# A change to a kernel

A Trainium2 kernel in Tile for eight cores. Each change is traced through the code before it is run; then its result is given, and at the end why.

## The inputs

From the reference program:

~~~python
kernel_name = 'mk_metaformer_d1_conv_nchw2048_r4_c02cf1'
_drawn_inputs = setup_float32
def setup_float32(seed: int=0):
    np.random.seed(seed)
    _w = jnp.asarray
    def _rec_inputs():
        import jax
        import jax.numpy as jnp
        _gk = jax.random.key(0)
        x = -0.0002221 + 1 * jax.random.normal(jax.random.fold_in(_gk, 1), (16, 512, 24, 8), jnp.float32)
        return x
    x = _rec_inputs()
    def _L0_conv_setup():
        import jax, jax.numpy as jnp
        from jax import lax
        import numpy as np
        B, C, H, W = (16, 512, 24, 8)
        CR = C // 8
        key = jax.random.key(0)
        k1, k2, k3, k4 = jax.random.split(key, 4)
        x = jax.random.normal(k1, (B, C, H, W), dtype=jnp.float32)
        fc1_w = jax.random.normal(k2, (CR, C), dtype=jnp.float32) * (1.0 / np.sqrt(C))
        fc2_w = jax.random.normal(k3, (C, CR), dtype=jnp.float32) * (1.0 / np.sqrt(CR))
        sa_w = jax.random.normal(k4, (1, 2, 7, 7), dtype=jnp.float32) * 0.1
        return {'x': x, 'fc1_w': fc1_w, 'fc2_w': fc2_w, 'sa_w': sa_w}
    _L0_conv_all = _L0_conv_setup()
    _L0_conv_in = {k: v for k, v in _L0_conv_all.items() if k in ('fc1_w', 'fc2_w', 'sa_w')}
    del _L0_conv_all
    def _L0_ffn_setup():
        import jax, jax.numpy as jnp
        import numpy as np
        EPS = 1e-05
        def _bitlinear(x, w):
            rms = jax.lax.rsqrt(jnp.maximum(jnp.mean(w * w), EPS))
            w_quant = jnp.clip(jnp.round(w * rms), -1.0, 1.0) / rms
            w_quant = jax.lax.stop_gradient(w_quant - w) + w
            scale = 127.0 / jnp.maximum(jnp.max(jnp.abs(x), axis=-1, keepdims=True), EPS)
            x_quant = jnp.clip(jnp.round(x * scale), -128.0, 127.0) / scale
            x_quant = jax.lax.stop_gradient(x_quant - x) + x
            return jnp.einsum('bsd,fd->bsf', x_quant, w_quant)
        key = jax.random.key(0)
        k1, k2, k3 = jax.random.split(key, 3)
        n_embd, d_ff = (512, 2048)
        B, S = (4, 512)
        x = jax.random.normal(k1, (B, S, n_embd), dtype=jnp.float32)
        w1 = jax.random.normal(k2, (d_ff, n_embd), dtype=jnp.float32) * 0.02
        w2 = jax.random.normal(k3, (n_embd, d_ff), dtype=jnp.float32) * 0.02
        return {'x': x, 'w1': w1, 'w2': w2}
    _L0_ffn_all = _L0_ffn_setup()
    _L0_ffn_in = {k: v for k, v in _L0_ffn_all.items() if k in ('w1', 'w2')}
    del _L0_ffn_all
    return {'x': x, 'L0_conv_fc1_w': _L0_conv_in['fc1_w'], 'L0_conv_fc2_w': _L0_conv_in['fc2_w'], 'L0_conv_sa_w': _L0_conv_in['sa_w'], 'L0_ffn_w1': _L0_ffn_in['w1'], 'L0_ffn_w2': _L0_ffn_in['w2']}
def setup_float32(seed=0):
    import zlib
    import numpy as np
    out = dict(_drawn_inputs(seed))
    spreads = {}
    factors = {}
    for name, (base, spread) in spreads.items():
        noise = np.random.default_rng([zlib.crc32(name.encode()), seed]).standard_normal(out[name].shape)
        drawn = base * np.exp(spread * noise) if base else spread * noise
        out[name] = jnp.asarray(drawn.astype(out[name].dtype))
    for name, factor in factors.items():
        out[name] = (out[name] * factor).astype(out[name].dtype)
    return out
def setup_inputs():
    return {k: jnp.asarray(v).astype(jnp.bfloat16) for k, v in setup_float32(0).items()}
~~~

## The kernel

This version passes the check below.

~~~python
import concourse.bass as bass
from concourse import mybir
from concourse.libnrt import (
    PhysicalAddress,
    get_dma_mask_from_physical,
    logical_to_physical_core_id,
)
from concourse.masks import make_identity
F32 = mybir.dt.float32
BF = mybir.dt.bfloat16
FP16 = mybir.dt.float16
ALU = mybir.AluOpType
ACT = mybir.ActivationFunctionType
AX = mybir.AxisListType
MAGIC = 1536.0
MESH = ("core_a", "core_b", "hbm")
PIECES = {0: [(0, 0, 128), (1, 0, 64)], 1: [(1, 64, 128), (2, 0, 128)]}
def input_shard_spec():
    return {
        "x": (MESH, None, None, None),
        "L0_ffn_w1": (MESH, None),
        "L0_ffn_w2": (None, MESH),
    }
def kernel(tc, ins, outs):
    nc = tc.nc
    x, fc1, fc2, saw = ins["x"], ins["L0_conv_fc1_w"], ins["L0_conv_fc2_w"], ins["L0_conv_sa_w"]
    w1, w2 = ins["L0_ffn_w1"], ins["L0_ffn_w2"]
    out = outs[0]
    V, S, T, G, SY = nc.vector, nc.scalar, nc.tensor, nc.gpsimd, nc.sync
    ET = mybir.EngineType
    with (
        tc.sbuf_pool(name="const", bufs=1) as cp,
        tc.tile_pool(name="dram", bufs=1, space=bass.MemoryType.DRAM) as dp,
        tc.psum_pool(name="ps", bufs=1) as pp,
    ):
        def psA(shape, dt, name):
            return pp.tile(shape, dt, tag="A", bufs=4, name=name)
        def psT(shape, dt, name):
            return pp.tile(shape, dt, tag="T", bufs=2, name=name)
        def psM(shape, dt, name):
            return pp.tile(shape, dt, tag="M", bufs=2, name=name)
        def sb(shape, dt, name):
            return cp.tile(shape, dt, name=name, tag=name, bufs=1)
        sumall = [sb([1, 8, 2], F32, f"sumall{k}") for k in range(2)]
        w1all = [sb([128, 8, 4, 128], BF, f"w1all{i}") for i in range(2)]
        w2all = sb([128, 8, 2, 512], BF, "w2all")
        gath = [[sb([128, 4, 384], BF, f"gath{k}{d}") for d in range(2)] for k in range(4)]
        xs = sb([128, 2, 4, 192], BF, "xs")
        xv = x.rearrange("b (p j) h w -> p b j (h w)", j=4)
        w1r = sb([128, 2, 512], BF, "w1r")
        w2r = sb([128, 4, 256], BF, "w2r")
        fc1r = sb([64, 512], BF, "fc1r")
        fc2r = sb([128, 4, 64], BF, "fc2r")
        pad = sb([47, 2, 15], BF, "pad")
        V.memset(pad[:], 0.0)
        SY.dma_start(out=xs[:, 0], in_=xv[:, 0])
        S.dma_start(out=xs[:, 1], in_=xv[:, 1])
        S.dma_start(out=pad[20:27, :, 4:11], in_=saw[0].rearrange("c h w -> h c w"))
        SY.dma_start(out=w1r[:], in_=w1.rearrange("(i p) c -> p i c", i=2))
        SY.dma_start(out=fc1r[:], in_=fc1[:, :])
        SY.dma_start(out=fc2r[:], in_=fc2.rearrange("(p j) r -> p j r", j=4))
        cc_cm = tc.collective(
            replica_groups=[list(range(8))],
            shared_outs=[*[t[:] for t in sumall], *[t[:] for t in w1all], w2all[:], *[g[:] for p in gath for g in p]], sems=13)
        cc = cc_cm.__enter__()
        ms_cm = tc.manual_schedule(engines={ET.PE, ET.DVE, ET.Activation, ET.Pool})
        ms_cm.__enter__()
        warm = sb([128, 1], F32, "warm")
        V.memset(warm[:], 0.0)
        S.activation(warm[:], warm[:], ACT.Gelu)
        idb = sb([128, 128], BF, "idb")
        make_identity(nc, idb[:])
        ones = sb([128, 128], F32, "ones")
        V.memset(ones[:], 1.0)
        nhalf = sb([128, 1], F32, "nhalf")
        V.memset(nhalf[:], -0.5)
        eps2 = sb([128, 1], F32, "eps2")
        V.memset(eps2[:], 1e-5)
        phalf = sb([128, 1], F32, "phalf")
        V.memset(phalf[:], 0.5)
        idh = sb([128, 128], FP16, "idh")
        make_identity(nc, idh[:])
        idf = sb([128, 128], F32, "idf")
        G.tensor_copy(idf[:], idb[:])
        rev = sb([96, 96], BF, "rev")
        G.memset(rev[:], 0.0)
        G.affine_select(out=rev[:], in_=rev[:], compare_op=ALU.not_equal, fill=1.0,
                        base=-95, pattern=[[1, 96]], channel_multiplier=1)
        sel = sb([128, 3, 2], BF, "sel")
        V.memset(sel[:], 0.0)
        V.memset(sel[:, 0, 0:1], 1.0)
        V.memset(sel[0:64, 1, 0:1], 1.0)
        V.memset(sel[64:128, 1, 1:2], 1.0)
        V.memset(sel[:, 2, 1:2], 1.0)
        pd = dp.tile([47, 30], BF, name="pd")
        SY.dma_start(out=pd[:], in_=pad[:].rearrange("p c w -> p (c w)"))
        traw = []
        for hf in range(2):
            t = sb([96, 720], BF, f"thalf{hf}")
            src = pd[0:1, 0:1]
            src = bass.AP(tensor=src.tensor, offset=src.offset + hf * 12 * 30, ap=[[30, 12], [1, 8], [1, 713]])
            SY.dma_start(out=t[:, 0:713], in_=src)
            traw.append(t)
        SY.dma_start(out=w2r[:], in_=w2.rearrange("(p j) f -> p j f", j=4))
        nxt = [sb([128, 512], BF, f"nxt{c}") for c in range(3)]
        xn = [sb([128, 512], BF, f"xn{c}") for c in range(3)]
        px, stt, mv, rs1 = {}, {}, {}, {}
        pT = [pp.tile([128, 4, n], BF, tag="A", bufs=4, name=f"xnT{n}") for n in (128, 256)]
        def x_transposes(c, psl, v):
            if c not in px:
                px[c] = (psA if c == 2 else psT)([128, 512], BF, "xp")
            for j in range(4):
                T.transpose(px[c][psl, j * 128:(j + 1) * 128], v[:, j, :], idb[:])
        def ln1_bn(c):
            st = stt[c] = sb([128, 6], F32, f"st{c}")
            V.bn_stats(st[:], px[c][:])
        def ln1_aggr(c):
            m = mv[c] = sb([128, 2], F32, f"mv{c}")
            V.bn_aggr(m[:], stt[c][:])
        def ln1_neg(c):
            S.activation(nxt[c][:], px[c][:], ACT.Identity, scale=-1.0, bias=mv[c][:, 0:1])
        def ln1_rs(c):
            m = mv[c]
            ve = sb([128, 1], F32, f"ve{c}")
            V.tensor_scalar(out=ve[:], in0=m[:, 1:2], scalar1=1e-6, scalar2=None, op0=ALU.add)
            rs1[c] = sb([128, 1], F32, f"rs{c}")
            G.tensor_tensor(out=rs1[c][:], in0=ve[:], in1=nhalf[:], op=ALU.pow)
        def ln1_apply(c):
            if c < 2:
                V.tensor_scalar(out=xn[c][:], in0=px[c][:], scalar1=mv[c][:, 0:1], scalar2=rs1[c][:],
                                op0=ALU.subtract, op1=ALU.mult)
            else:
                V.tensor_scalar(out=xn[c][:], in0=nxt[c][:], scalar1=rs1[c][:], scalar2=-1.0, op0=ALU.mult, op1=ALU.mult)
        def ln1_transposes(c):
            for j in range(4):
                T.transpose(pT[c > 0][:, j, max(c - 1, 0) * 128:max(c, 1) * 128], xn[c][:, j * 128:(j + 1) * 128], idb[:])
        ssum = sb([128, 4], F32, "ssum")
        mysum = sb([1, 2, 2], F32, "mysum")
        def sumsq(k, i, w):
            junk = sb([128, 512], BF, f"sqw{k}{i}")
            S.activation(junk[:], w, ACT.Square, accum_out=ssum[:, 2 * k + i:2 * k + i + 1])
        def send_sum(k):
            pm = psM([1, 2], F32, "pm_sum")
            T.matmul(pm[:], lhsT=ones[:, 0:1], rhs=ssum[:, 2 * k:2 * k + 2], start=True, stop=True)
            return pm
        def send_sum2(k, pm):
            S.copy(mysum[:, k, :], pm[:])
            inc = cc.remote_dma_broadcast_einops(sumall[k][:], mysum[:, k, :], remote_sem=cc.sems[k],
                                                 repeat="R p f -> S p R f")
            cc.wait_inc(cc.sems[k], inc, acquire=[sumall[k][:]])
        th = [sb([128, 1], F32, f"th{k}") for k in range(2)]
        th2 = [sb([128, 1], F32, f"th2{k}") for k in range(2)]
        def threshold(k):
            pm = psM([128, 16], F32, "pm_bc")
            T.matmul(pm[:], lhsT=ones[0:1, :], rhs=sumall[k][:].rearrange("o r k -> o (r k)"), start=True, stop=True)
            return pm
        ggs = [sb([128, 1], F32, f"gg{k}") for k in range(2)]
        def threshold2(k, pm, step):
            gg = ggs[k]
            if step == 0:
                V.tensor_reduce(gg[:], pm[:], axis=AX.X, op=ALU.add)
                return
            V.tensor_scalar(out=gg[:], in0=gg[:], scalar1=0.25 / (2048 * 512), scalar2=0.25e-5, op0=ALU.mult, op1=ALU.max)
            G.tensor_tensor(out=th[k][:], in0=gg[:], in1=phalf[:], op=ALU.pow)
        def rms_scale(k):
            G.tensor_scalar(out=th2[k][:], in0=th[k][:], scalar1=2.0, scalar2=0.0, op0=ALU.mult, op1=ALU.add)
        tern = {}
        def ternary_cmp(k, wt, name, fill=lambda n: None):
            sh = [128, 4, wt.shape[-1]] if k == 0 else list(wt.shape)
            pos = sb(sh, BF, f"wpos{name}")
            neg = sb(sh, BF, f"wneg{name}")
            tern[name] = (pos, neg, sb(sh, BF, f"wq{name}"))
            V.tensor_scalar(out=pos[:], in0=wt, scalar1=th[k][:], scalar2=None, op0=ALU.is_gt)
            fill(0)
            V.tensor_scalar(out=neg[:], in0=wt, scalar1=-1.0, scalar2=th[k][:], op0=ALU.mult, op1=ALU.is_gt)
            fill(1)
        def ternary_send(k, allt, sem, name):
            pos, neg, q = tern[name]
            (V if k else G).tensor_tensor(out=q[:], in0=pos[:], in1=neg[:], op=ALU.subtract)
            fl = allt[:].rearrange("p r a b -> p r (a b)")
            inc = cc.remote_dma_broadcast_einops(fl, q[:].rearrange("p a b -> p (a b)"),
                                                 remote_sem=sem, repeat="R p f -> S p R f")
            cc.wait_inc(sem, inc, acquire=[allt[:]])
        thalf = []
        def conv_compact(hf):
            if True:
                tcmp = sb([96, 2, 24, 8], BF, f"tcmp{hf}")
                G.tensor_copy(tcmp[:], traw[hf][:].rearrange("p (h c w) -> p c h w", c=2, w=15)[:, :, :, 0:8])
                thalf.append(tcmp[:].rearrange("p c h w -> p c (h w)"))
        tz = {}
        TZ = {"A": (0, 0, 0, 128, 0), "B": (0, 0, 128, 64, 0), "C": (1, 64, 0, 64, 64), "D": (1, 0, 64, 128, 64)}
        for name in "ABCD":
            tz[name] = sb([128, 2, 256], BF, f"tz{name}")
            V.memset(tz[name][:, :, 192 * (1 - TZ[name][0]):192 * (1 - TZ[name][0]) + 64], 0.0)
        def toeplitz(name):
            b, prow, t0, nt, c0 = TZ[name]
            pt = psT([128, 2, 192], BF, "tzp")
            for ch in range(2):
                for hf in range(2):
                    T.matmul(
                        pt[prow:prow + nt, ch, 96 * (1 - hf):96 * (1 - hf) + 96],
                        lhsT=thalf[hf][:, ch, t0:t0 + nt], rhs=rev[:], is_transpose=True)
            S.copy(tz[name][prow:prow + nt, :, c0:c0 + 192], pt[prow:prow + nt, :, :])
        x1 = [sb([128, 512], BF, f"x1_{c}") for c in range(3)]
        xc = [sb([128, 512], BF, f"xc{c}") for c in range(3)]
        avf = [sb([128, 1], F32, f"avf{c}") for c in range(3)]
        mean1 = [sb([128, 1], F32, f"mean1{c}") for c in range(3)]
        yy = [sb([128, 512], BF, f"yy_{c}") for c in range(3)]
        xnT = sb([128, 4, 384], BF, "xnT")
        pool = [sb([128, 4, 2], BF, f"pool{b}") for b in range(2)]
        hs = [sb([64, 1], BF, f"hs{b}") for b in range(2)]
        tca = [sb([128, 512], BF, f"tca{b}") for b in range(2)]
        cak2 = [sb([128, 4], BF, f"cak2{b}") for b in range(2)]
        ssb = [sb([128, 2, 2], BF, f"ssb{b}") for b in range(2)]
        tg = [sb([128, 2], F32, f"tg{b}") for b in range(2)]
        pca = {}
        def at_avg(b):
            pv = psM([128, 4], F32, "pm_avg")
            cs = [c for c, _, _ in PIECES[b]]
            for j in range(4):
                for n, c in enumerate(cs):
                    T.matmul(pv[:, j:j + 1], lhsT=xn[c][:, j * 128:(j + 1) * 128], rhs=sel[:, c, b:b + 1],
                             start=(n == 0), stop=(n == len(cs) - 1))
            S.mul(pool[b][:, :, 0], pv[:], 1.0 / 192.0)
        def at_xnT(b):
            for p, t0, t1 in (((0, 0, 128), (1, 128, 192)) if b == 0 else ((1, 192, 384),)):
                S.copy(xnT[:, :, t0:t1], pT[p][:, :, t0 - 128 * p:t1 - 128 * p])
        fold = sb([128, 4, 168], BF, "fold")
        def at_max_fold(b, step):
            o = b * 192
            if step == 0:
                V.tensor_tensor(out=fold[:, :, 0:96], in0=xnT[:, :, o:o + 96], in1=xnT[:, :, o + 96:o + 192], op=ALU.max)
            elif step == 1:
                V.tensor_tensor(out=fold[:, :, 96:144], in0=fold[:, :, 0:48], in1=fold[:, :, 48:96], op=ALU.max)
            elif step == 2:
                V.tensor_tensor(out=fold[:, :, 144:168], in0=fold[:, :, 96:120], in1=fold[:, :, 120:144], op=ALU.max)
            else:
                V.tensor_reduce(pool[b][:, :, 1], fold[:, :, 144:168], axis=AX.X, op=ALU.max)
        pmx = sb([128, 2, 4], BF, "pmx")
        def at_max0(part):
            V.tensor_reduce(pmx[:, part, :], pT[part][:, :, 0:128 - 64 * part], axis=AX.X, op=ALU.max)
        def at_max0_join():
            V.tensor_tensor(out=pool[0][:, :, 1], in0=pmx[:, 0, :], in1=pmx[:, 1, :], op=ALU.max)
        def at_fc1(b):
            ph = psM([64, 2], F32, "pm_h")
            for j in range(4):
                T.matmul(ph[:], lhsT=fc1T[:, j, :], rhs=pool[b][:, j, :], start=(j == 0), stop=(j == 3))
            return ph
        def at_relu(b, ph):
            hr = sb([64, 2], F32, f"hr{b}")
            with nc.allow_low_precision(reason="a sum of two values, rounded once for the matmul"):
                S.activation(hr[:], ph[:], ACT.Relu, accum_out=hs[b][:])
        def at_fc2(b):
            pc = pca[b] = psT([128, 512], F32, "pca")
            T.matmul(pc[:], lhsT=hs[b][:].to_broadcast([64, 128]), rhs=fc2T[:], start=True, stop=True)
            pk = psM([128, 4], F32, "pm_col")
            for j in range(4):
                T.matmul(pk[:, j:j + 1], lhsT=fc2T[:, j * 128:(j + 1) * 128], rhs=hs[b][:], start=True, stop=True)
            S.activation(tca[b][:], pc[:], ACT.Tanh, scale=0.5)
            cak = sb([128, 4], F32, f"cak{b}")
            S.activation(cak[:], pk[:], ACT.Tanh, scale=0.5)
            return cak
        def at_gain(b, cak):
            V.tensor_scalar(out=tca[b][:], in0=tca[b][:], scalar1=1.0, scalar2=None, op0=ALU.add)
            V.tensor_scalar(out=cak2[b][:], in0=cak[:], scalar1=0.5 / 512, scalar2=0.5 / 512, op0=ALU.mult, op1=ALU.add)
        def at_mean(b):
            psv = psM([128, 2], F32, "pm_sv")
            if b == 0:
                cols = [(0, 0, 128), (1, 128, 192)]
            else:
                cols = [(0, 128, 256), (1, 256, 384)]
            for n, k0, k1_ in cols:
                for j in range(4):
                    T.matmul(psv[0:k1_ - k0, n:n + 1], lhsT=xnT[:, j, k0:k1_], rhs=cak2[b][:, j:j + 1], start=(j == 0), stop=(j == 3))
            for n, k0, k1_ in cols:
                S.copy(ssb[b][0:k1_ - k0, 0, n:n + 1], psv[0:k1_ - k0, n:n + 1])
            for n, (c, p0, p1) in enumerate(PIECES[b]):
                S.copy(avf[c][p0:p1, :], psv[p0:p1, n:n + 1])
        def at_y(b):
            for n, (c, p0, p1) in enumerate(PIECES[b]):
                V.tensor_tensor_reduce(out=yy[c][p0:p1, :], in0=tca[b][p0:p1, :], in1=xn[c][p0:p1, :], scale=0.5,
                                       scalar=-3.0e38, op0=ALU.mult, op1=ALU.max,
                                       accum_out=ssb[b][p0:p1, 1, n:n + 1])
        def at_conv(b, n):
            pg = psM([128, 1], F32, "pm_g")
            k = 0
            for ch in range(2):
                for pn, (tn, (c, p0, p1)) in enumerate(zip("AB" if b == 0 else "CD", PIECES[b])):
                    T.matmul(pg[:], lhsT=tz[tn][p0:p1, ch, n * 128:(n + 1) * 128],
                             rhs=ssb[b][p0:p1, ch, pn:pn + 1], start=(k == 0), stop=(k == 3))
                    k += 1
            S.activation(tg[b][:, n:n + 1], pg[:], ACT.Tanh, scale=0.5)
        def at_gate(b, n):
            V.tensor_scalar(out=tg[b][:, n:n + 1], in0=tg[b][:, n:n + 1], scalar1=0.5, scalar2=0.5, op0=ALU.mult, op1=ALU.add)
        def at_center(b, n):
            c, p0, p1 = PIECES[b][n]
            V.tensor_scalar(out=yy[c][p0:p1, :], in0=yy[c][p0:p1, :], scalar1=avf[c][p0:p1, :], scalar2=None, op0=ALU.subtract)
        def at_out(b, n):
            c, p0, p1 = PIECES[b][n]
            V.scalar_tensor_tensor(out=xc[c][p0:p1, :], in0=yy[c][p0:p1, :], scalar=tg[b][p0:p1, n:n + 1],
                                   in1=nxt[c][p0:p1, :], op0=ALU.mult, op1=ALU.subtract)
        def at_res(b, n):
            c, p0, p1 = PIECES[b][n]
            G.tensor_scalar(out=mean1[c][p0:p1, :], in0=avf[c][p0:p1, :], scalar1=tg[b][p0:p1, n:n + 1],
                            scalar2=mv[c][p0:p1, 0:1], op0=ALU.mult, op1=ALU.add)
        def residual(c):
            G.tensor_scalar(out=x1[c][:], in0=xc[c][:], scalar1=mean1[c][:], scalar2=None, op0=ALU.add)
        w1v = [w[:].rearrange("p r j f -> p j r f") for w in w1all]
        q1T = [sb([128, 4, 128], BF, f"q1T{c}") for c in range(3)]
        q2T = [sb([128, 16, 128], BF, f"q2T{c}") for c in range(3)]
        k1 = [sb([128, 1], F32, f"k1{c}") for c in range(3)]
        hm = [sb([128, 8], F32, f"hm{c}") for c in range(3)]
        hmj = [sb([128, 4], F32, f"hmj{c}") for c in range(3)]
        k1a = [sb([128, 1], F32, f"k1a{c}") for c in range(3)]
        hh = [sb([128, 2048], BF, f"h{c}") for c in range(3)]
        def norm2(c, fill=lambda n: None):
            am = sb([128, 4], F32, f"am{c}")
            fill(1)
            V.tensor_reduce(am[:, 0:1], xc[c][:], axis=AX.X, op=ALU.max, apply_absolute_value=True)
            fill(2)
            V.tensor_scalar(out=am[:, 1:2], in0=am[:, 0:1], scalar1=1e-5 * (1e-5 ** 0.5), scalar2=1.0 / 127.0,
                            op0=ALU.max, op1=ALU.mult)
            fill(3)
            V.reciprocal(am[:, 2:3], am[:, 1:2])
            q1 = sb([128, 512], FP16, f"q1{c}")
            V.tensor_scalar(out=q1[:], in0=xc[c][:], scalar1=am[:, 2:3], scalar2=MAGIC, op0=ALU.mult, op1=ALU.add)
            return q1, am
        vsum = [sb([128, 2], F32, f"vs{c}") for c in range(3)]
        def norm2_sq(c):
            sqc = sb([128, 512], BF, f"sqc{c}")
            S.activation(sqc[:], xc[c][:], ACT.Square, accum_out=vsum[c][:, 0:1])
            S.activation(vsum[c][:, 1:2], vsum[c][:, 0:1], ACT.Identity, scale=1.0 / 512.0, bias=eps2[:])
        def norm2_rs(c, am):
            vs = vsum[c]
            G.tensor_tensor(out=k1a[c][:], in0=am[:, 1:2], in1=th2[0][:], op=ALU.mult)
            rs = sb([128, 1], F32, f"rs2{c}")
            G.tensor_tensor(out=rs[:], in0=vs[:, 1:2], in1=nhalf[:], op=ALU.pow)
            return rs
        def fc1_transposes():
            pt = psM([128, 4, 64], BF, "fc1p")
            for j in range(4):
                T.transpose(pt[:, j, :], fc1r[:, j:512:4], idb[0:64, 0:64])
            S.copy(fc1T[:], pt[:])
        def fc2_transposes():
            pt = psM([64, 512], BF, "fc2p")
            for j in range(4):
                T.transpose(pt[:, j * 128:(j + 1) * 128], fc2r[:, j, :], idb[:])
            S.copy(fc2T[:], pt[:])
        fc1T = sb([128, 4, 64], BF, "fc1T")
        fc2T = sb([64, 512], BF, "fc2T")
        w1t = sb([128, 4, 256], BF, "w1t")
        w2t = sb([128, 2, 512], BF, "w2t")
        def w1_transposes():
            pt = psA([128, 4, 256], BF, "w1p")
            for j in range(4):
                for i in range(2):
                    T.transpose(pt[:, j, i * 128:(i + 1) * 128], w1r[:, i, j:512:4], idb[:])
            return pt
        def w2_transposes():
            pt = psA([128, 2, 512], BF, "w2p")
            for j in range(4):
                for i in range(2):
                    T.transpose(pt[:, i, j * 128:(j + 1) * 128], w2r[:, j, i * 128:(i + 1) * 128], idb[:])
            return pt
        def q1_transposes(c, q1):
            for h in range(2):
                pq = psT([128, 2, 128], FP16, "q1p")
                for j in range(2):
                    jj = 2 * h + j
                    T.transpose(pq[:, j, :], q1[:, jj * 128:(jj + 1) * 128], idh[:])
                S.activation(q1T[c][:, 2 * h:2 * h + 2, :], pq[:], ACT.Copy, bias=-MAGIC)
        def k1_scale(c, am, rs):
            G.tensor_tensor(out=k1[c][:], in0=k1a[c][:], in1=rs[:], op=ALU.mult)
        def mm1_group(c, n, mid=None):
            pa = psA([128, 512], F32, "pa")
            for j in range(4):
                T.matmul(pa[:], lhsT=q1T[c][:, j, :], rhs=w1v[n // 2][:, j, 4 * (n % 2):4 * (n % 2) + 4, :], start=(j == 0), stop=(j == 3))
                if mid and j in mid:
                    mid[j]()
            S.activation(hh[c][:, n * 512:(n + 1) * 512], pa[:], ACT.Gelu, scale=k1[c][:])
        def hmax(c, n):
            V.tensor_reduce(hm[c][:, n:n + 1], hh[c][:, n * 512:(n + 1) * 512], axis=AX.X, op=ALU.max, apply_absolute_value=True)
        q2 = [sb([128, 2048], FP16, f"q2{c}") for c in range(3)]
        def quant2(c):
            m = hm[c]
            V.tensor_scalar(out=hmj[c][:], in0=m[:, 0:4], scalar1=1.0 / 127.0, scalar2=1e-5 / 127.0,
                            op0=ALU.mult, op1=ALU.max, accum_out=m[:, 5:6])
            V.reciprocal(m[:, 6:7], m[:, 5:6])
            for hf in range(2):
                hs_ = slice(hf * 1024, (hf + 1) * 1024)
                V.tensor_scalar(out=q2[c][:, hs_], in0=hh[c][:, hs_], scalar1=m[:, 6:7], scalar2=MAGIC, op0=ALU.mult, op1=ALU.add)
            G.tensor_tensor(out=m[:, 7:8], in0=m[:, 5:6], in1=th2[1][:], op=ALU.mult)
        def q2_transposes(c, hf, eng):
            pq = psT([128, 8, 128], FP16, "q2p")
            for k in range(8):
                T.transpose(pq[:, k, :], q2[c][:, (hf * 8 + k) * 128:(hf * 8 + k + 1) * 128], idh[:])
            dst = q2T[c][:, hf * 8:hf * 8 + 8, :]
            if eng is S:
                S.activation(dst, pq[:], ACT.Copy, bias=-MAGIC)
            else:
                V.tensor_scalar(out=dst, in0=pq[:], scalar1=-MAGIC, scalar2=None, op0=ALU.add)
        oT = {(b, hf): sb([128, 2, 192], BF, f"oT{b}{hf}") for b in range(2) for hf in range(2)}
        oo = [sb([128, 512], BF, f"o{c}") for c in range(3)]
        ov = out.rearrange("(r b) (p j) h w -> b p r (j h w)", b=2, j=4)
        def send(b, hf, last=False):
            k = 2 * b + hf
            sems = cc.sems[5 + 2 * k:7 + 2 * k]
            src = oT[b, hf][:].rearrange("p j t -> p (j t)")
            dst = ov[b][:, :, hf * 384:(hf + 1) * 384]
            for arm in tc.SwitchCoreId([ET.Pool, ET.SP, *([ET.Activation] if last else [])], n=256):
                node = arm.node_id_4
                rank = arm.logical % 8
                home = arm.logical - rank
                phys = [logical_to_physical_core_id(home + r, node, trn_type="TRN2") for r in range(8)]
                masks = [get_dma_mask_from_physical(p, phys[0]) for p in phys]
                if rank == 0:
                    cc.wait_entry_barrier(synchronizes=[g[:] for g in gath[k]])
                    SY.dma_start(out=dst[:, 0, :], in_=src)
                    for d, first in ((0, 1), (1, 0)):
                        total = sum(bin(m).count("1") for m in masks[4 * d + first:4 * d + 4])
                        cc.wait_inc(sems[d], total, acquire=[gath[k][d][:]])
                        (S if last and d else SY).dma_start(out=dst[:, 4 * d + first:4 * d + 4, :], in_=gath[k][d][:, first:4, :])
                else:
                    pa = PhysicalAddress.from_phys(phys[0], node_id=node)
                    cc.remote_dma(gath[k][rank // 4][:, rank % 4, :], src, remote_sem=sems[rank // 4], pid=pa.pnc,
                                  routing_id=pa.rid, dma_engine_mask=masks[rank])
        def mm2(c, cs_, mid=None):
            po = psA([128, cs_.stop - cs_.start], F32, "po")
            for k in range(16):
                n, rr = k // 4, k % 4
                T.matmul(po[:], lhsT=q2T[c][:, k, :], rhs=w2all[:, 4 * (n % 2) + rr, n // 2, cs_], start=(k == 0), stop=(k == 15))
                if mid and k in mid:
                    mid[k]()
            V.scalar_tensor_tensor(out=oo[c][:, cs_], in0=po[:], scalar=hm[c][:, 7:8], in1=x1[c][:, cs_], op0=ALU.mult, op1=ALU.add)
        x1T = sb([128, 4, 128], BF, "x1T")
        k2b = sb([128, 128], F32, "k2b")
        def last_x1T():
            pq = psT([128, 4, 128], BF, "x1p")
            for j in range(4):
                T.transpose(pq[:, j, :], x1[2][:, j * 128:(j + 1) * 128], idb[:])
            S.copy(x1T[:], pq[:])
        def last_k2():
            pk = psM([128, 128], F32, "pm_k2")
            T.matmul(pk[:], lhsT=hm[2][:, 7:8].to_broadcast([128, 128]), rhs=idf[:], start=True, stop=True)
            S.copy(k2b[:], pk[:])
        def mm2_last(order, mid=None):
            po = {j: psA([128, 128], F32, "poT") for j, _ in order}
            n_done = 0
            for j, half in order:
                for k in range(8 * half, 8 * half + 8):
                    n, rr = k // 4, k % 4
                    T.matmul(po[j][:], lhsT=w2all[:, 4 * (n % 2) + rr, n // 2, j * 128:(j + 1) * 128], rhs=q2T[2][:, k, :],
                             start=(k == 0), stop=(k == 15))
                    if mid and n_done in mid:
                        mid[n_done]()
                    n_done += 1
                if half == 1:
                    tmp = sb([128, 128], F32, f"otmp{j}")
                    V.tensor_tensor(out=tmp[:], in0=po[j][:], in1=k2b[:], op=ALU.mult)
                    V.tensor_tensor(out=oT[1, j // 2][:, j % 2, 64:192], in0=tmp[:], in1=x1T[:, j, :], op=ALU.add)
        def out_half(c, hf):
            pq = psT([128, 2, 128], BF, "op")
            for j in range(2):
                jj = 2 * hf + j
                T.transpose(pq[:, j, :], oo[c][:, jj * 128:(jj + 1) * 128], idb[:])
            if c == 0:
                S.copy(oT[0, hf][:, :, 0:128], pq[:])
            else:
                S.copy(oT[0, hf][:, :, 128:192], pq[:, :, 0:64])
                S.copy(oT[1, hf][:, :, 0:64], pq[:, :, 64:128])
        H0, H1 = slice(0, 256), slice(256, 512)
        x_transposes(0, slice(0, 128), xs[:, 0, :, 0:128])
        x_transposes(1, slice(0, 64), xs[:, 0, :, 128:192])
        ln1_bn(0)
        x_transposes(1, slice(64, 128), xs[:, 1, :, 0:64])
        x_transposes(2, slice(0, 128), xs[:, 1, :, 64:192])
        sumsq(0, 0, w1r[:, 0])
        sumsq(0, 1, w1r[:, 1])
        ln1_aggr(0)
        ln1_rs(0)
        ln1_bn(1)
        pt = w1_transposes()
        pm = send_sum(0)
        ln1_aggr(1)
        ln1_rs(1)
        send_sum2(0, pm)
        ln1_apply(0)
        fc1_transposes()
        ln1_transposes(0)
        ln1_neg(0)
        ln1_apply(1)
        fc2_transposes()
        ln1_neg(1)
        ln1_transposes(1)
        at_max0(0)
        at_max0(1)
        at_max0_join()
        at_avg(0)
        S.copy(w1t[:, 0:2], pt[:, 0:2])
        pm = threshold(0)
        ph = at_fc1(0)
        at_relu(0, ph)
        ln1_bn(2)
        threshold2(0, pm, 0)
        ln1_aggr(2)
        threshold2(0, pm, 1)
        ln1_rs(2)
        conv_compact(0)
        conv_compact(1)
        cak = at_fc2(0)
        S.copy(w1t[:, 2:4], pt[:, 2:4])
        ln1_neg(2)
        ternary_cmp(0, w1t[:, :, 0:128], "1a")
        at_gain(0, cak)
        at_xnT(0)
        ternary_send(0, w1all[0], cc.sems[2], "1a")
        ln1_apply(2)
        at_mean(0)
        ln1_transposes(2)
        at_y(0)
        toeplitz("A")
        toeplitz("B")
        at_center(0, 0)
        at_xnT(1)
        at_avg(1)
        sumsq(1, 0, w2r[:, 0:2].rearrange("p i c -> p (i c)"))
        at_conv(0, 0)
        at_conv(0, 1)
        pend = {}
        toeplitz("C")
        toeplitz("D")
        at_max_fold(1, 0)
        ternary_cmp(0, w1t[:, :, 128:256], "1b", lambda n: at_max_fold(1, n + 1))
        ternary_send(0, w1all[1], cc.sems[3], "1b")
        at_max_fold(1, 3)
        at_gate(0, 0)
        at_out(0, 0)
        pend["ph"] = at_fc1(1)
        at_relu(1, pend["ph"])
        rms_scale(0)
        cak = at_fc2(1)
        sumsq(1, 1, w2r[:, 2:4].rearrange("p i c -> p (i c)"))
        pt = w2_transposes()
        pm1 = send_sum(1)
        send_sum2(1, pm1)
        n2 = norm2(0)
        norm2_sq(0)
        rs = norm2_rs(0, n2[1])
        k1_scale(0, n2[1], rs)
        at_gate(0, 1)
        at_gain(1, cak)
        busy = psM([128, 512], F32, "busy")
        T.matmul(busy[:], lhsT=idb[:], rhs=xn[0][:], start=True, stop=True)
        T.matmul(busy[:, 0:64], lhsT=idb[:], rhs=xn[0][:, 0:64], start=True, stop=True)
        q1_transposes(0, n2[0])
        at_mean(1)
        S.copy(w2t[:, 0], pt[:, 0])
        at_y(1)
        pm = threshold(1)
        threshold2(1, pm, 0)
        threshold2(1, pm, 1)
        rms_scale(1)
        T.matmul(busy[:, 0:320], lhsT=idb[:], rhs=xn[0][:, 0:320], start=True, stop=True)
        at_center(0, 1)
        at_out(0, 1)
        at_res(0, 0)
        at_res(0, 1)
        residual(0)
        S.copy(w2t[:, 1], pt[:, 1])
        mm1_group(0, 0, {0: lambda: at_conv(1, 0), 3: lambda: at_conv(1, 1)})
        at_center(1, 0)
        at_gate(1, 0)
        at_out(1, 0)
        def fill1(n):
            if n == 3:
                at_center(1, 1)
            elif n == 2:
                at_gate(1, 1)
        n2 = norm2(1, fill1)
        norm2_sq(1)
        rs = norm2_rs(1, n2[1])
        k1_scale(1, n2[1], rs)
        mm1_group(0, 1)
        at_out(1, 1)
        ternary_cmp(1, w2t[:], "2")
        pend["n2"] = norm2(2)
        ternary_send(1, w2all, cc.sems[4], "2")
        mm1_group(0, 2, {3: lambda: q1_transposes(1, n2[0])})
        mm1_group(0, 3)
        n2 = pend["n2"]
        mm1_group(1, 0)
        mm1_group(1, 1)
        q1_transposes(2, n2[0])
        norm2_sq(2)
        rs = norm2_rs(2, n2[1])
        k1_scale(2, n2[1], rs)
        at_res(1, 0)
        at_res(1, 1)
        residual(1)
        residual(2)
        hmax(0, 0)
        hmax(0, 1)
        hmax(0, 2)
        hmax(0, 3)
        quant2(0)
        mm1_group(1, 2)
        mm1_group(1, 3)
        hmax(1, 0)
        hmax(1, 1)
        mm1_group(2, 0)
        hmax(1, 2)
        mm1_group(2, 1, {1: last_x1T})
        hmax(1, 3)
        quant2(1)
        mm1_group(2, 2)
        q2_transposes(0, 0, S)
        hmax(2, 0)
        mm1_group(2, 3)
        q2_transposes(0, 1, S)
        hmax(2, 1)
        hmax(2, 2)
        hmax(2, 3)
        quant2(2)
        mm2(0, H0, {2: lambda: q2_transposes(1, 0, S), 10: lambda: q2_transposes(1, 1, S)})
        mm2(1, H0, {9: lambda: q2_transposes(2, 0, S), 13: lambda: out_half(0, 0)})
        mm2(0, H1, {8: lambda: (out_half(1, 0), send(0, 0))})
        mm2(1, H1, {6: lambda: out_half(0, 1)})
        mm2_last([(0, 0), (1, 0), (0, 1), (1, 1)],
                 {0: lambda: q2_transposes(2, 1, V), 3: lambda: (out_half(1, 1), send(0, 1)), 12: last_k2})
        send(1, 0)
        mm2_last([(2, 0), (2, 1)])
        mm2_last([(3, 0), (3, 1)])
        send(1, 1, True)
        ms_cm.__exit__(None, None, None)
        cc_cm.__exit__(None, None, None)
~~~

## The check

Each version is built for the chip and then run in the instruction-level simulator with its race detector on. The run must end, and the outputs must be finite and agree with the reference within bounds. A version can fail by a data race, a semaphore race, a deadlock, NaN or inf, wrong values, a read of memory that it has not written, or a refusal by the build. The simulator fills memory that was never written with NaN and refuses most reads of bytes that still belong to an earlier tile. Tile gives a tile its slot at its first write; tiles of one tag take their slots in the order in which the code first writes them, while other ready work may be reordered; a deadlock over slots is found when the kernel is built.

## Change 1, to the kernel above

~~~diff
--- before.py
+++ after.py
@@ -165,15 +165,13 @@
         def rms_scale(k):
             G.tensor_scalar(out=th2[k][:], in0=th[k][:], scalar1=2.0, scalar2=0.0, op0=ALU.mult, op1=ALU.add)
         tern = {}
-        def ternary_cmp(k, wt, name, fill=lambda n: None):
-            sh = [128, 4, wt.shape[-1]] if k == 0 else list(wt.shape)
-            pos = sb(sh, BF, f"wpos{name}")
-            neg = sb(sh, BF, f"wneg{name}")
-            tern[name] = (pos, neg, sb(sh, BF, f"wq{name}"))
-            V.tensor_scalar(out=pos[:], in0=wt, scalar1=th[k][:], scalar2=None, op0=ALU.is_gt)
-            fill(0)
-            V.tensor_scalar(out=neg[:], in0=wt, scalar1=-1.0, scalar2=th[k][:], op0=ALU.mult, op1=ALU.is_gt)
-            fill(1)
+        def ternary_cmp(k, wt, name, step):
+            if step == 0:
+                sh = [128, 4, wt.shape[-1]] if k == 0 else list(wt.shape)
+                tern[name] = [sb(sh, BF, f"w{n}{name}") for n in ("pos", "neg", "q")]
+                V.tensor_scalar(out=tern[name][0][:], in0=wt, scalar1=th[k][:], scalar2=None, op0=ALU.is_gt)
+            else:
+                V.tensor_scalar(out=tern[name][1][:], in0=wt, scalar1=-1.0, scalar2=th[k][:], op0=ALU.mult, op1=ALU.is_gt)
         def ternary_send(k, allt, sem, name):
             pos, neg, q = tern[name]
             (V if k else G).tensor_tensor(out=q[:], in0=pos[:], in1=neg[:], op=ALU.subtract)
@@ -183,24 +181,25 @@
             cc.wait_inc(sem, inc, acquire=[allt[:]])
         thalf = []
         def conv_compact(hf):
-            if True:
-                tcmp = sb([96, 2, 24, 8], BF, f"tcmp{hf}")
-                G.tensor_copy(tcmp[:], traw[hf][:].rearrange("p (h c w) -> p c h w", c=2, w=15)[:, :, :, 0:8])
-                thalf.append(tcmp[:].rearrange("p c h w -> p c (h w)"))
+            tcmp = sb([96, 2, 24, 8], BF, f"tcmp{hf}")
+            G.tensor_copy(tcmp[:], traw[hf][:].rearrange("p (h c w) -> p c h w", c=2, w=15)[:, :, :, 0:8])
+            thalf.append(tcmp[:].rearrange("p c h w -> p c (h w)"))
         tz = {}
         TZ = {"A": (0, 0, 0, 128, 0), "B": (0, 0, 128, 64, 0), "C": (1, 64, 0, 64, 64), "D": (1, 0, 64, 128, 64)}
         for name in "ABCD":
             tz[name] = sb([128, 2, 256], BF, f"tz{name}")
             V.memset(tz[name][:, :, 192 * (1 - TZ[name][0]):192 * (1 - TZ[name][0]) + 64], 0.0)
-        def toeplitz(name):
+        tzp = {}
+        def toeplitz(name, evac):
             b, prow, t0, nt, c0 = TZ[name]
-            pt = psT([128, 2, 192], BF, "tzp")
+            if evac:
+                S.copy(tz[name][prow:prow + nt, :, c0:c0 + 192], tzp[name][prow:prow + nt, :, :])
+                return
+            pt = tzp[name] = (psA if b else psT)([128, 2, 192], BF, "tzp")
             for ch in range(2):
                 for hf in range(2):
-                    T.matmul(
-                        pt[prow:prow + nt, ch, 96 * (1 - hf):96 * (1 - hf) + 96],
-                        lhsT=thalf[hf][:, ch, t0:t0 + nt], rhs=rev[:], is_transpose=True)
-            S.copy(tz[name][prow:prow + nt, :, c0:c0 + 192], pt[prow:prow + nt, :, :])
+                    T.matmul(pt[prow:prow + nt, ch, 96 * (1 - hf):96 * (1 - hf) + 96],
+                             lhsT=thalf[hf][:, ch, t0:t0 + nt], rhs=rev[:], is_transpose=True)
         x1 = [sb([128, 512], BF, f"x1_{c}") for c in range(3)]
         xc = [sb([128, 512], BF, f"xc{c}") for c in range(3)]
         avf = [sb([128, 1], F32, f"avf{c}") for c in range(3)]
@@ -222,9 +221,13 @@
                     T.matmul(pv[:, j:j + 1], lhsT=xn[c][:, j * 128:(j + 1) * 128], rhs=sel[:, c, b:b + 1],
                              start=(n == 0), stop=(n == len(cs) - 1))
             S.mul(pool[b][:, :, 0], pv[:], 1.0 / 192.0)
-        def at_xnT(b):
-            for p, t0, t1 in (((0, 0, 128), (1, 128, 192)) if b == 0 else ((1, 192, 384),)):
-                S.copy(xnT[:, :, t0:t1], pT[p][:, :, t0 - 128 * p:t1 - 128 * p])
+        def at_xnT0(E):
+            if E is V:
+                V.tensor_copy(xnT[:, :, 0:128], pT[0][:])
+            else:
+                S.copy(xnT[:, :, 128:192], pT[1][:, :, 0:64])
+        def at_xnT1():
+            S.copy(xnT[:, :, 192:384], pT[1][:, :, 64:256])
         fold = sb([128, 4, 168], BF, "fold")
         def at_max_fold(b, step):
             o = b * 192
@@ -500,94 +503,97 @@
         pm = threshold(0)
         ph = at_fc1(0)
         at_relu(0, ph)
+        S.copy(w1t[:, 2:4], pt[:, 2:4])
         ln1_bn(2)
         threshold2(0, pm, 0)
         ln1_aggr(2)
+        conv_compact(0)
         threshold2(0, pm, 1)
+        conv_compact(1)
         ln1_rs(2)
-        conv_compact(0)
-        conv_compact(1)
+        at_xnT0(V)
         cak = at_fc2(0)
-        S.copy(w1t[:, 2:4], pt[:, 2:4])
+        toeplitz("A", False)
+        toeplitz("B", False)
+        at_xnT0(S)
         ln1_neg(2)
-        ternary_cmp(0, w1t[:, :, 0:128], "1a")
+        ternary_cmp(0, w1t[:, :, 0:128], "1a", 0)
+        ternary_cmp(0, w1t[:, :, 0:128], "1a", 1)
         at_gain(0, cak)
-        at_xnT(0)
         ternary_send(0, w1all[0], cc.sems[2], "1a")
+        at_mean(0)
+        at_y(0)
+        toeplitz("A", True)
+        toeplitz("B", True)
         ln1_apply(2)
-        at_mean(0)
-        ln1_transposes(2)
-        at_y(0)
-        toeplitz("A")
-        toeplitz("B")
-        at_center(0, 0)
-        at_xnT(1)
-        at_avg(1)
-        sumsq(1, 0, w2r[:, 0:2].rearrange("p i c -> p (i c)"))
         at_conv(0, 0)
         at_conv(0, 1)
-        pend = {}
-        toeplitz("C")
-        toeplitz("D")
-        at_max_fold(1, 0)
-        ternary_cmp(0, w1t[:, :, 128:256], "1b", lambda n: at_max_fold(1, n + 1))
-        ternary_send(0, w1all[1], cc.sems[3], "1b")
-        at_max_fold(1, 3)
+        ln1_transposes(2)
+        at_xnT1()
+        at_avg(1)
+        at_center(0, 0)
+        ternary_cmp(0, w1t[:, :, 128:256], "1b", 0)
         at_gate(0, 0)
         at_out(0, 0)
-        pend["ph"] = at_fc1(1)
-        at_relu(1, pend["ph"])
+        ternary_cmp(0, w1t[:, :, 128:256], "1b", 1)
+        ternary_send(0, w1all[1], cc.sems[3], "1b")
+        sumsq(1, 0, w2r[:, 0:2].rearrange("p i c -> p (i c)"))
+        toeplitz("C", False)
+        toeplitz("D", False)
+        toeplitz("C", True)
         rms_scale(0)
-        cak = at_fc2(1)
-        sumsq(1, 1, w2r[:, 2:4].rearrange("p i c -> p (i c)"))
-        pt = w2_transposes()
-        pm1 = send_sum(1)
-        send_sum2(1, pm1)
-        n2 = norm2(0)
+        n2 = norm2(0, lambda n: at_max_fold(1, n - 2) if n > 1 else None)
+        at_max_fold(1, 2)
+        at_max_fold(1, 3)
         norm2_sq(0)
         rs = norm2_rs(0, n2[1])
         k1_scale(0, n2[1], rs)
+        ph = at_fc1(1)
+        at_relu(1, ph)
+        pt = w2_transposes()
+        q1_transposes(0, n2[0])
+        cak = at_fc2(1)
+        toeplitz("D", True)
+        sumsq(1, 1, w2r[:, 2:4].rearrange("p i c -> p (i c)"))
+        pm = send_sum(1)
+        send_sum2(1, pm)
+        at_center(0, 1)
         at_gate(0, 1)
+        at_out(0, 1)
         at_gain(1, cak)
-        busy = psM([128, 512], F32, "busy")
-        T.matmul(busy[:], lhsT=idb[:], rhs=xn[0][:], start=True, stop=True)
-        T.matmul(busy[:, 0:64], lhsT=idb[:], rhs=xn[0][:, 0:64], start=True, stop=True)
-        q1_transposes(0, n2[0])
         at_mean(1)
         S.copy(w2t[:, 0], pt[:, 0])
         at_y(1)
-        pm = threshold(1)
-        threshold2(1, pm, 0)
-        threshold2(1, pm, 1)
-        rms_scale(1)
-        T.matmul(busy[:, 0:320], lhsT=idb[:], rhs=xn[0][:, 0:320], start=True, stop=True)
-        at_center(0, 1)
-        at_out(0, 1)
         at_res(0, 0)
         at_res(0, 1)
         residual(0)
         S.copy(w2t[:, 1], pt[:, 1])
-        mm1_group(0, 0, {0: lambda: at_conv(1, 0), 3: lambda: at_conv(1, 1)})
+        mm1_group(0, 0)
+        mm1_group(0, 1, {0: lambda: at_conv(1, 0), 2: lambda: at_conv(1, 1)})
         at_center(1, 0)
         at_gate(1, 0)
         at_out(1, 0)
+        pm = threshold(1)
+        threshold2(1, pm, 0)
         def fill1(n):
             if n == 3:
                 at_center(1, 1)
             elif n == 2:
-                at_gate(1, 1)
+                threshold2(1, pm, 1)
         n2 = norm2(1, fill1)
         norm2_sq(1)
+        rms_scale(1)
         rs = norm2_rs(1, n2[1])
         k1_scale(1, n2[1], rs)
-        mm1_group(0, 1)
+        at_gate(1, 1)
         at_out(1, 1)
-        ternary_cmp(1, w2t[:], "2")
-        pend["n2"] = norm2(2)
+        ternary_cmp(1, w2t[:], "2", 0)
+        ternary_cmp(1, w2t[:], "2", 1)
+        n2b = norm2(2)
         ternary_send(1, w2all, cc.sems[4], "2")
         mm1_group(0, 2, {3: lambda: q1_transposes(1, n2[0])})
         mm1_group(0, 3)
-        n2 = pend["n2"]
+        n2 = n2b
         mm1_group(1, 0)
         mm1_group(1, 1)
         q1_transposes(2, n2[0])
~~~

### Trace

1. Hunks, in order.
- `ternary_cmp` becomes two calls selected by `step`; the SBUF tiles are named `w{n}{name}`.
- `conv_compact` drops `if True`.
- `toeplitz(name, evac)` splits the PE transposes from the S copy. Tiles C and D move from tag T to tag A, and handles are kept in `tzp`.
- `at_xnT` becomes `at_xnT0(E)`, with V copying `pT[0]` and S copying `pT[1]` columns 0:64, plus `at_xnT1()`.
- The main sequence is reordered on PE, V, S and G, affecting tags A, T and M. `busy` and `pend` go.

2. Names. The comprehension over `("pos", "neg", "q")` yields `wpos1a`, `wneg1a`, `wq1a`, all distinct tags with `bufs=1`. `ternary_send` unpacks `pos, neg, q` in that order. Step 0 writes index 0 and step 1 writes index 1. Each of "1a", "1b" and "2" is called with 0 and then 1 before its send, so `q` never subtracts unwritten bytes. For k=1 the shape is `list(wt.shape)` = [128, 2, 512], equal to `w2all` without its rank dimension.

3. Does any stale handle survive? `pend` has no remaining use. `pt` from `w1_transposes` is used by `S.copy(w1t[:, 2:4], pt[:, 2:4])` before `pt = w2_transposes()`. `fill1` reads `pm` at call time; the last binding before `norm2(1, fill1)` is `pm = threshold(1)`. The lambda `q1_transposes(1, n2[0])` fires inside `mm1_group(0, 2, ...)`, while `n2` is still `norm2(1)`'s result; `n2 = n2b` follows. All bindings are right.

4. Tag T, two slots. First writes: px0, px1, pca0, tzp A, tzp B, q1p, q1p, pca1, then the later q1p tiles.
- pca0 needs px0 or px1: both are last read by `ln1_apply` and `ln1_neg` for c=0 and 1, issued earlier. A takes the other.
- B needs pca0, whose only reader is the `tca` tanh on S, inside `at_fc2(0)`. That tanh waits on PE matmuls ahead of B in PE's order, and no S instruction before it needs B. No cycle.
- The two q1p tiles need A and B: copies `toeplitz("A", True)` and `("B", True)` stand before `at_conv(0, 0)`, well before `q1_transposes(0, ...)`.
- pca1 needs the first q1p, read by the S activation just before. The order holds.

5. Tag A, four slots. First writes: px2, w1p, pT0, pT1, then C, D, w2p, pa(0,0), pa(0,1).
- C needs px2 or w1p: px2's readers are `ln1_bn(2)` and `ln1_neg(2)`; `ln1_apply(2)` reads `nxt[2]`, so it adds none. Free.
- D needs the other: w1p's copy of 2:4 is now even earlier. Free.
- w2p needs pT0: readers `at_max0(0)` and `at_xnT0(V)`, both earlier.
- pa(0,0) needs pT1, read last by `at_xnT1()`, before `at_avg(1)`.
- pa(0,1) needs C, whose copy follows the D transposes. D's copy comes only after `at_fc2(1)`; could PE stall before it for D's slot? PE's tag A demand before that copy is w2p alone, already served by pT0. Closed.

6. Tag M, two slots. Order: pm_bc0, pm_h0, pm_col0, pm_sv0, pm_g, pm_g, pm_avg1, pm_h1, pm_col1, pm_sum1, pm_sv1, pm_g, pm_g, pm_bc1. pm_col0 can follow the relu that frees pm_h0; pm_sv0 can use pm_bc0, read by `threshold2(0, pm, 0)` on V before `at_gain(0, cak)`. pm_sum1 uses pm_h1 after `at_relu(1)`. pm_sv1 uses pm_col1 after the `cak` tanh. The b=1 pm_g tiles use pm_sum1 and pm_sv1, copied by S before `mm1_group(0, 0)`. pm_bc1 needs a pm_g, freed by a tanh issued in group (0,1). No missing release.

7. Engine cycles in the reordered middle. PE: A, B, at_mean(0), at_conv(0,0), at_conv(0,1), ln1_transposes(2), at_avg(1), C, D, at_fc1(1), w2 transposes, q1, at_fc2(1). S: at_mean copies, A and B copies, two tanh, at_xnT1. V: at_gain(0), at_y(0), ln1_apply(2), at_center(0,0), cmp 1b, at_gate(0,0). The conv needs tz (S, earlier) and `ssb[0]` column 1 (at_y, earlier). ln1_transposes(2) needs `xn[2]` from V's ln1_apply(2), which precedes the gate. G runs both `conv_compact` calls before A's transposes need `thalf`, and `ln1_rs(2)` before ln1_apply(2). Every edge points backwards in code.

8. Does `norm2(0)` before `at_out(0, 1)` read unwritten rows? `PIECES[0]` gives c=0 rows 0 to 128 in piece 0; piece 1 is c=1. `at_out(0, 0)` covers all of `xc[0]`. For `norm2(1)`, rows 0:64 come from `at_out(0, 1)` and rows 64:128 from `at_out(1, 0)`, both earlier. `norm2(2)` follows `at_out(1, 1)`, preceded by `at_center(1, 1)` from `fill1(3)` and by `at_gate(1, 1)`. Covered.

9. Fold fills. `norm2` calls fill with 1, 2, 3; the lambda gives nothing, step 0, step 1, and steps 2 and 3 follow explicitly. `pool[1][:, :, 1]` is thus written before `at_fc1(1)`, and `xnT` 192:384 before step 0. The column-0 half comes from `at_avg(1)`.

10. Scales. `rms_scale(0)` precedes `norm2_rs(0)`; `fill1(2)` issues the `th[1]` pow on G before `rms_scale(1)` and before compare "2". `th2[1]` is first read in `quant2(0)`.

11. New operand: `V.tensor_copy(xnT[:, :, 0:128], pT[0][:])` reads bf16 PSUM and writes bf16 SBUF, [128, 4, 128] on both sides. The Trainium skill's PSUM page permits VectorE reads of any dtype at element alignment. S reads `pT[1]` at 0:64, then PE writes `pT[1]` at 128:256 in the same bank (4·256·2 = 2048 bytes). Tile orders same-bank pairs within one tensor, so no collision arises. C writes partitions 64:128 only, and its copy reads exactly those.

12. Interleaved conv in `mm1_group(0, 1)`: pg is a different tile and therefore bank from pa, so its `start` cannot clear pa's written bits by the PSUM page's zero region. n=1 uses `w1v[0]`, and `tz` C and D are copied earlier on S. The `busy` removal takes only matmuls whose result nobody read.

13. Cross-core: broadcasts keep the order sum0, 1a, 1b, sum1, 2 with the same semaphores and buffers. `threshold(1)` waits on `sumall[1]`, sent earlier by every core; nothing in a sender's path to it needs that sum.

14. Forecast: the riskiest access is the tag A placement of C and D with D's late copy; `at_xnT0(V)` and `at_xnT1()` free pT0 and pT1 for w2p and the first pa. No fault was found, so a pass is expected.

Verdict before the run: it passes the check (chance of passing: 90 in 100).

### Result

The version passed the check.

## Why change 1 passed

A near version deadlocked:

~~~text
concourse.bass_interp.DeadlockException: Deadlock detected!
Tile q1p_521 (needed by I-522, InstMatmult from kernel.py::373) is waiting for a slot of tag 'T' of pool 'ps' (bufs=2); all of that tag's slots are held by tzp_477, tzp_482.
If the tiles on a line above must be live at the same time, raise bufs= for their tag or give some of them another tag.
Core 0, ins I-523, InstMatmult from kernel.py::373 deadlocked waiting for instruction I-522, InstMatmult from kernel.py::373 to start in instruction I-523
Core 0, ins I-524, InstActivation from kernel.py::374 deadlocked waiting for instruction I-523, InstMatmult from kernel.py::373 to complete in instruction I-524
[cut]
~~~

From that version to this one:

~~~diff
--- before.py
+++ after.py
@@ -196,5 +196,5 @@
                 S.copy(tz[name][prow:prow + nt, :, c0:c0 + 192], tzp[name][prow:prow + nt, :, :])
                 return
-            pt = tzp[name] = psT([128, 2, 192], BF, "tzp")
+            pt = tzp[name] = (psA if b else psT)([128, 2, 192], BF, "tzp")
             for ch in range(2):
                 for hf in range(2):
@@ -539,7 +539,7 @@
         ternary_send(0, w1all[1], cc.sems[3], "1b")
         sumsq(1, 0, w2r[:, 0:2].rearrange("p i c -> p (i c)"))
-        sumsq(1, 1, w2r[:, 2:4].rearrange("p i c -> p (i c)"))
         toeplitz("C", False)
         toeplitz("D", False)
+        toeplitz("C", True)
         rms_scale(0)
         n2 = norm2(0, lambda n: at_max_fold(1, n - 2) if n > 1 else None)
@@ -554,8 +554,8 @@
         q1_transposes(0, n2[0])
         cak = at_fc2(1)
+        toeplitz("D", True)
+        sumsq(1, 1, w2r[:, 2:4].rearrange("p i c -> p (i c)"))
         pm = send_sum(1)
         send_sum2(1, pm)
-        toeplitz("C", True)
-        toeplitz("D", True)
         at_center(0, 1)
         at_gate(0, 1)
~~~

The place most likely to break is the two-slot tag T around `q1_transposes(0, n2[0])`. The S queue runs in code order, so a tile whose only reader is a later `S.copy` holds its slot until then.

The near version shows it. There `pt = tzp[name] = psT(...)` put C and D in T, with both copies after `send_sum2(1, pm)`. Tile q1p_521 waited on `tzp_477, tzp_482`. These are C and D: the tiles of a tag are first written in code order, and C and D are the last two of tag T before the first q1p. Those copies stood on S behind the q1 activation I-524, which waited for I-523, and that for I-522, whose tile had no slot. The rule comes from the message: when all of its tag's slots are held, a new tile needs one of them released.

Here `(psA if b else psT)` leaves T with A and B, whose copies precede `at_conv(0, 0)`, so both q1p tiles find slots. In tag A, C and D follow px2 and w1p, released by `ln1_neg(2)` and `S.copy(w1t[:, 2:4], pt[:, 2:4])`. w2p takes the slot pT0 leaves after `at_xnT0(V)`, and the first pa the one pT1 leaves after `at_xnT1()`. `toeplitz("C", True)` also now stands ahead of the q1 activation, while D's copy stays behind it harmlessly, since no q1p tile shares tag A and w2p, which PE writes ahead of the q1 transposes, does not need D's slot. Each of the two measures alone is not run.

The trace in hindsight. Steps 4 and 5 decided it: the counts of tags T and A put every releasing copy ahead of the tile that needs the slot, and step 5 asked about D's late copy and closed it on tag A demand being w2p alone. Step 6 lists tag M only from pm_bc0 on, which is enough for the reordered part. The result settles the doubts over slots, late-bound names and reordered reads for the build and simulator; it settles nothing about a chip.

To carry over. When a PSUM tile's evacuation is split from its matmuls and moved later on an in-order queue, list the tag's first writes in code order and check that no instruction ahead of the evacuation on that queue needs a tile waiting for that slot.
